# Eight chained attention, memory, feed-forward and expert stages over 4096 tokens

A Trainium2 kernel in Tile, and a series of changes to it. Each change is traced through the code, then its result is given.

The activations of all 4096 tokens stay in SBUF as `X`, 32 tiles of 128 tokens, and eight stages update them in the order of `STAGES` before they are stored at the end. The packed weights of each stage or layer are loaded by DMA into two rotating slots; `load_slot` appends a tile to the list `ready` in the order of `plan`, and `take_slot` removes the oldest one. Most stage bodies are Python generators that `weave` advances in turn, so that the code of several groups or batches is interleaved. TensorE does the projections and transposes into PSUM tiles of the tags `sm` (two slots) and `big` (three slots), and ScalarE, VectorE and GpSimd do the activations, normalisation and residual adds. Tile derives the waits from the tile accesses and gives a slot to a new tile when the earlier one has been released.

## The inputs

The reference program's inputs, by name, type and shape:

~~~text
L0_attn_x: float32 [16, 256, 128]
L0_attn_wq: float32 [128, 128]
L0_attn_bq: float32 [128]
L0_attn_wu: float32 [128, 128]
L0_attn_bu: float32 [128]
L0_ffn_Wqkv: float32 [6, 128, 3072]
L0_ffn_q_scale: float32 [6, 64]
L0_ffn_k_scale: float32 [6, 64]
L0_ffn_Wo: float32 [6, 1024, 128]
L0_ffn_ln_g: float32 [6, 128]
L0_ffn_ln_b: float32 [6, 128]
L0_ffn_W1: float32 [6, 128, 682]
L0_ffn_b1: float32 [6, 682]
L0_ffn_W2: float32 [6, 341, 128]
L0_ffn_b2: float32 [6, 128]
L1_attn_w_attn: float32 [384, 128]
L1_attn_w_proj: float32 [128, 128]
L1_ffn_w_gate: int32 [384, 128]
L1_ffn_w_up: int32 [384, 128]
L1_ffn_w_down: int32 [128, 384]
L2_attn_reg_gate_w: float32 [1, 128]
L2_attn_reg_gate_b: float32 [1]
L2_attn_reg_addr_w: float32 [8, 128]
L2_attn_reg_addr_b: float32 [8]
L2_attn_reg_val_w: float32 [128, 128]
L2_attn_reg_val_b: float32 [128]
L2_attn_reg_q_w: float32 [128, 128]
L2_attn_reg_q_b: float32 [128]
L2_attn_mem_gate_w: float32 [1, 128]
L2_attn_mem_gate_b: float32 [1]
L2_attn_mem_addr_w: float32 [16, 128]
L2_attn_mem_addr_b: float32 [16]
L2_attn_mem_val_w: float32 [128, 128]
L2_attn_mem_val_b: float32 [128]
L2_attn_mem_q_w: float32 [128, 128]
L2_attn_mem_q_b: float32 [128]
L2_attn_comb_w: float32 [128, 384]
L2_attn_comb_b: float32 [128]
L2_attn_ln_g: float32 [128]
L2_attn_ln_b: float32 [128]
L2_ffn_wqkv: float32 [2, 128, 1536]
L2_ffn_q_scale: float32 [2, 64]
L2_ffn_k_scale: float32 [2, 64]
L2_ffn_wo: float32 [2, 512, 128]
L2_ffn_ln_g: float32 [2, 128]
L2_ffn_ln_b: float32 [2, 128]
L2_ffn_w1: float32 [2, 128, 682]
L2_ffn_b1: float32 [2, 682]
L2_ffn_w2: float32 [2, 341, 128]
L2_ffn_b2: float32 [2, 128]
L3_attn_W_basis: float32 [64, 128]
L3_attn_W_v: float32 [128, 128]
L3_attn_b_v: float32 [128]
L3_attn_W_o: float32 [128, 128]
L3_attn_b_o: float32 [128]
L3_ffn_Wr: float32 [128, 8]
L3_ffn_br: float32 [8]
L3_ffn_W1: float32 [8, 128, 512]
L3_ffn_b1: float32 [8, 512]
L3_ffn_W2: float32 [8, 512, 128]
L3_ffn_b2: float32 [8, 128]
~~~

## The kernel

This version passes the check below. Parts that the changes do not touch are left out, as marked.

~~~python
import math
from contextlib import ExitStack
import numpy as np
import concourse.bass as bass
import concourse.tile as tile
from concourse import mybir
from concourse._compat import with_exitstack
F32 = mybir.dt.float32
I32 = mybir.dt.int32
AF = mybir.ActivationFunctionType
ALU = mybir.AluOpType
AX = mybir.AxisListType
P = 128
D = 128
NB, SEQ = 16, 256
NTOK = NB * SEQ
NT = NTOK // P
NG = NTOK // 512
NEG = -1.0e30
EPS = 1e-5
SLOT = 5664
LW1, LW2 = 768, 384
def local_cfg(heads, window, depth):
# ... lines 24 to 32 left out
    return dict(H=heads, W=window, KB=window + 64, depth=depth, at=at, n=off,
                G=1 if heads == 16 else 2, HH=16 if heads == 16 else 8,
                NU=2 if heads == 16 else 1)
LOCAL0 = local_cfg(16, 32, 6)
LOCAL2 = local_cfg(8, 64, 2)
def offsets(parts):
    at, off = {}, 0
    for name, n in parts:
        at[name] = (off, off + n)
        off += n
    assert off <= SLOT, off
    return at, off
A_AT, A_N = offsets((("wq", 512), ("wu", 2048), ("bq", 16), ("bu", D)))
C_AT, C_N = offsets((("wqkv", 384), ("wp", D), ("cos", 8), ("sin", 8)))
M_AT, M_N = offsets((
    ("ws", 26), ("bs", 26), ("wv", 256), ("bv", 256), ("wq", 256), ("bt", 4),
    ("wh", D), ("wr", D), ("wm", D), ("bc", D), ("g", D), ("b", D), ("mask", 1024),
))
E_AT, E_N = offsets((("wb", 64), ("wv", D), ("bv", D), ("wo", D), ("bo", D), ("mask", 512)))
X1_AT, X1_N = offsets((("w1", 4096),))
X2_AT, X2_N = offsets((("w2", 4096), ("b1", 32), ("wr", 8), ("br", 8), ("b2", D), ("iota", 8)))
C_CONST, C_CONST_N = offsets((
# ... lines 55 to 58 left out
STAGES = ("A", "B", "C", "F", "M", "L", "E", "X")
def weave(bodies, width=2, lag=1):
    active, bodies, wait = [], iter(bodies), 0
    more = True
    while True:
        if more and len(active) < width and wait <= 0:
            body = next(bodies, None)
            more = body is not None
            if more:
                active.append(body)
                wait = lag
        wait -= 1
        if not active and not more:
            return
        for body in list(active):
            if next(body, active) is active:
                active.remove(body)
@with_exitstack
def tile_kernel(ctx: ExitStack, tc: tile.TileContext, d, out):
    nc = tc.nc
    mm = nc.tensor.matmul
    cpool = ctx.enter_context(tc.tile_pool(name="cpool", bufs=1))
    slots = ctx.enter_context(tc.tile_pool(name="slots", bufs=2))
    ps = ctx.enter_context(tc.tile_pool(name="ps", bufs=1, space=bass.MemoryType.PSUM))
    def big(name):
        return ps.tile([P, 1024], F32, tag="big", name=name, bufs=3)
    def sm(name):
        return ps.tile([P, 512], F32, tag="sm", name=name, bufs=2)
    X = cpool.tile([P, NT, D], F32, tag="X", name="X")
    Y = cpool.tile([P, NT, D], F32, tag="Y", name="Y")
    cst = cpool.tile([P, C_CONST_N], F32, tag="cst", name="cst")
    def c_(name):
        return cst[:, C_CONST[name][0]:C_CONST[name][1]]
    xv = d["x"].rearrange("(g t p) f -> g p t f", p=P, t=4)
    nc.scalar.dma_start(cst, d["consts"])
    for g in range(NG):
        nc.sync.dma_start(X[:, 4 * g:4 * g + 4, :], xv[g])
    ident = c_("ident")
    half = c_("half")
    plan = []
    for s in STAGES:
        if s == "B":
            plan += [("wl0", l, LOCAL0["n"]) for l in range(LOCAL0["depth"])]
        elif s == "L":
            plan += [("wl2", l, LOCAL2["n"]) for l in range(LOCAL2["depth"])]
        elif s == "X":
            plan += [("wx1", None, X1_N), ("wx2", None, X2_N)]
        else:
            plan += [{"A": ("wa", None, A_N), "C": ("wc", None, C_N), "F": ("wf", None, 1152),
                      "M": ("wm", None, M_N), "E": ("we", None, E_N)}[s]]
    ready = []
    def load_slot():
        if not plan:
            return
        key, l, n = plan.pop(0)
        if key == "wf":
            t = slots.tile([P, SLOT], I32, tag="slot", name="slot_" + key)
        else:
            t = slots.tile([P, SLOT], F32, tag="slot", name=f"slot_{key}_{l}")
        src = d[key] if l is None else d[key][l]
        cut = (n + 3) // 4
        for a in range(0, n, cut):
            e = min(n, a + cut)
            nc.sync.dma_start(t[:, a:e], src[:, a:e])
        ready.append(t)
    def take_slot():
        return ready.pop(0)
    load_slot()
    load_slot()
    def rsqrt(t):
        nc.gpsimd.tensor_tensor(t, t, half.to_broadcast([P, t.shape[1]]), ALU.pow)
    def norm4(pool, src, tag, out_tile=None):
        st = pool.tile([P, 4, 6], F32, tag="ln_st", name="st_" + tag)
        mv = pool.tile([P, 4, 2], F32, tag="ln_mv", name="mv_" + tag)
        rs = pool.tile([P, 4], F32, tag="ln_rs", name="rs_" + tag)
        xn = out_tile
        if xn is None:
            xn = pool.tile([P, 4, D], F32, tag="ln_xn", name="xn_" + tag)
        for t in range(4):
            nc.vector.bn_stats(st[:, t, :], src[:, t, :])
            nc.vector.bn_aggr(mv[:, t, :], st[:, t, :])
        nc.vector.tensor_scalar_add(rs, mv[:, :, 1], EPS)
        rsqrt(rs)
        for t in range(4):
            nc.vector.tensor_scalar(
                xn[:, t, :], src[:, t, :], mv[:, t, 0:1], rs[:, t:t + 1], ALU.subtract, ALU.mult
            )
        return xn
    def transpose4(src4, name):
        pt = sm(name)
        for t in range(4):
            nc.tensor.transpose(pt[:, t * P:(t + 1) * P], src4(t), ident)
        return pt
    def normT(pool, g, tag):
        xn = norm4(pool, X[:, 4 * g:4 * g + 4, :], f"{tag}{g}")
        pt = transpose4(lambda t: xn[:, t, :], f"xnT_{tag}{g}")
        xnT = pool.tile([P, 512], F32, tag="ln_xnT", name=f"xnTs_{tag}{g}")
        nc.scalar.copy(xnT, pt)
        return xn, xnT
    def add_x(g, bias, S=None):
        xg = (X if S is None else S)[:, 4 * g:4 * g + 4, :]
        nc.gpsimd.tensor_tensor(xg, xg, bias.unsqueeze(1).to_broadcast([P, 4, D]), ALU.add)
    def acc_x(g, p4, S=None):
        xg = (X if S is None else S)[:, 4 * g:4 * g + 4, :]
        nc.vector.tensor_tensor(xg, p4.rearrange("p (t f) -> p t f", t=4), xg, ALU.add)
    def softmax(pool, src, shape, scale, tag, mask=None, normalise=True):
        a, k = shape
        s = pool.tile([P, a, k], F32, tag="sm_s", name="s_" + tag, bufs=3)
        mx = pool.tile([P, a], F32, tag="sm_mx", name="mx_" + tag)
        if mask is not None:
            nc.vector.tensor_tensor(s, src, mask.unsqueeze(1).to_broadcast([P, a, k]), ALU.add)
            src = s
        nc.vector.tensor_reduce(mx, src, AX.X, ALU.max)
        nc.vector.tensor_tensor(s, src, mx.unsqueeze(2).to_broadcast([P, a, k]), ALU.subtract)
        nc.scalar.activation(s, s, AF.Exp, scale=scale)
        r = pool.tile([P, a], F32, tag="sm_r", name="r_" + tag)
        nc.vector.tensor_reduce(r, s, AX.X, ALU.add)
        nc.vector.reciprocal(r, r)
        if normalise:
            nc.gpsimd.tensor_tensor(s, s, r.unsqueeze(2).to_broadcast([P, a, k]), ALU.mult)
        return s, r
    def stage_a():
        w = take_slot()
# ... lines 182 to 187 left out
        with tc.tile_pool(name="a1", bufs=1) as a1, tc.tile_pool(name="a2", bufs=3) as a2:
            for sc in range(2):
                xnT = []
                for g in range(4):
                    xn = norm4(a2, X[:, 4 * (4 * sc + g):4 * (4 * sc + g) + 4, :], f"a{sc}{g}")
                    pt = transpose4(lambda t: xn[:, t, :], f"axT{sc}{g}")
                    xs = a1.tile([P, 512], F32, tag=f"xnT{g}", name=f"xnT_{sc}_{g}")
                    nc.scalar.copy(xs, pt)
                    xnT.append(xs)
                    add_x(4 * sc + g, bu)
                QT = a1.tile([P, 512, 16], F32, tag="QT", name=f"QT{sc}")
                OT = a1.tile([P, 512, 16], F32, tag="OT", name=f"OT{sc}")
                for e in range(16):
                    pq = sm(f"pq{sc}_{e}")
                    for g in range(4):
                        mm(pq[32 * g:32 * g + 32, :], lhsT=wq[:, e, :], rhs=xnT[g], start=True, stop=True)
                    if e % 2:
                        nc.vector.tensor_scalar_add(QT[:, :, e], pq, bq[:, e:e + 1])
# ... lines 206 to 208 left out
                OTf = OT.rearrange("p t e -> p (t e)")
                weave((attn_a(a2, QTf[:, 256 * a:256 * a + 256], OTf[:, 256 * a:256 * a + 256], scale, f"{sc}_{a}")
                       for a in range(32)), width=3, lag=2)
                for g in range(4):
                    py = sm(f"py{sc}_{g}")
                    for t in range(4):
                        for e in range(16):
                            mm(py[:, t * P:(t + 1) * P],
                               lhsT=OT[32 * g:32 * g + 8, t * P:(t + 1) * P, e],
                               rhs=wu[32 * g:32 * g + 8, e, :], start=(e == 0), stop=(e == 15))
                    acc_x(4 * sc + g, py)
    def attn_a(pool, q, o, scale, tag):
        pv = sm("pv" + tag)
        for h in range(2):
            nc.tensor.transpose(pv[:, h * P:(h + 1) * P], q[:, h * P:(h + 1) * P], ident)
        V = pool.tile([P, 2, 4, 32], F32, tag="aV", name="aV" + tag)
# ... lines 225 to 242 left out
        qa = pool.tile([P, 256], F32, tag="aQ", name="aQ" + tag)
        nc.scalar.copy(qa, pa[:, 0:256])
        yield
        PT = pool.tile([P, 2, 2, 2, 256], F32, tag="aP", name="aP" + tag)
# ... lines 247 to 264 left out
        r = pool.tile([P, 8], F32, tag="aR", name="aR" + tag)
        nc.vector.reciprocal(r, pof[:, :, 9])
        on = pool.tile([P, 8, 32], F32, tag="aO", name="aO" + tag)
# ... lines 268 to 274 left out
    def stage_local(cfg, sfx):
        with tc.tile_pool(name="l2" + sfx, bufs=2) as l2:
            for g in range(NG):
                norm4(l2, X[:, 4 * g:4 * g + 4, :], f"y{sfx}{g}", Y[:, 4 * g:4 * g + 4, :])
            def layer_bodies(layer):
                w = take_slot()
                tag = f"{sfx}{layer}_"
                at = cfg["at"]
                qs = w[:, at["qs"][0]:at["qs"][1]].rearrange("p (s c) -> p s c", s=2)
                TC = l2.tile([P, 2, 2, 64], F32, tag="TC", name="TC" + tag)
                TS = l2.tile([P, 2, 2, 64], F32, tag="TS", name="TS" + tag)
                for n, (t, base) in enumerate(((TC, "cos"), (TS, "sin"))):
                    nc.gpsimd.tensor_tensor(
                        t.rearrange("p i q e -> p i (q e)"),
                        c_(base + sfx).rearrange("p (i c) -> p i c", i=2),
                        qs[:, n, :].unsqueeze(1).to_broadcast([P, 2, P]), ALU.mult)
                for b in range(NB):
                    if b == 2 and layer:
                        load_slot()
                    yield local_attn(cfg, sfx, l2, w, TC, TS, b, f"{tag}{b}")
                for g in range(NG):
                    yield local_ffn(cfg, l2, w, g, f"{tag}{g}", layer == cfg["depth"] - 1)
            weave((body for layer in range(cfg["depth"]) for body in layer_bodies(layer)), lag=10)
            load_slot()
    def local_attn(cfg, sfx, pool, w, TC, TS, b, tag):
        H, LB, KB, G, HH = cfg["H"], cfg["W"], cfg["KB"], cfg["G"], cfg["HH"]
# ... lines 301 to 307 left out
        xs = pool.tile([P, LB + SEQ], F32, tag="xsT", name="xsT" + tag)
# ... lines 309 to 311 left out
        QT = pool.tile([P, NP, SEQ], F32, tag="QT", name="QT" + tag)
        KT = pool.tile([P, NP, LB + SEQ], F32, tag="KT", name="KT" + tag)
        nc.gpsimd.memset(KT[:, :, 0:LB], 0.0)
        yield
        def project(i, u):
# ... lines 317 to 321 left out
            t1 = pool.tile([P, 1024], F32, tag="t1", name="t1" + t_)
            t2 = pool.tile([P, 1024], F32, tag="t2", name="t2" + t_)
            heads = lambda t: t.rearrange("p (h e) -> p h e", e=64)
            nc.scalar.activation(t2, pq, AF.Square)
            rn = pool.tile([P, 16], F32, tag="rn", name="rn" + t_)
# ... lines 327 to 341 left out
        def turn(i, u, qn):
            for m in range(2):
                pt = transpose4(lambda t: qn[:, 512 * m + P * t:512 * m + P * t + P], f"pqT{tag}_{i}{u}{m}")
                is_k, lo = (u, 4 * m) if G == 1 else (m, 0)
                dst = KT[:, lo:lo + 4, LB + P * i:LB + P * i + P] if is_k else QT[:, lo:lo + 4, P * i:P * i + P]
                nc.scalar.copy(dst, pt.rearrange("p (c t) -> p c t", c=4))
        def values(j):
            pv = big(f"pv{tag}_{j}")
            for c in range(inner // 512):
                mm(pv[0:KB, 512 * c:512 * c + 512], lhsT=xs[:, 64 * j:64 * j + KB],
                   rhs=wqkv[:, 2 * inner + 512 * c:2 * inner + 512 * c + 512], start=True, stop=True)
            vt = pool.tile([P, inner], F32, tag="V", name=f"V{tag}_{j}", bufs=5)
            nc.scalar.copy(vt[0:KB, :], pv[0:KB, 0:inner])
            return vt
# ... lines 356 to 368 left out
        OT = []
# ... lines 370 to 384 left out
        def weights(i, hg, s):
            t_ = f"{tag}_{i}{hg}"
            PT = pool.tile([P, 8, P], F32, tag="PT", name="PT" + t_)
            for r in range(2):
                pt = sm(f"pPT{t_}{r}")
                for c in range(4):
                    nc.tensor.transpose(pt[0:KB, P * c:P * c + P], s[:, 4 * r + c, :], ident)
                nc.scalar.copy(PT[0:KB, 4 * r:4 * r + 4, :], pt[0:KB, :].rearrange("p (c t) -> p c t", c=4))
            return PT
        def read(i, hg, PT):
            if hg == 0:
                OT.append(pool.tile([P, NP, P], F32, tag="OT", name=f"OT{tag}_{i}"))
            pO = sm(f"pO{tag}_{i}{hg}")
            for c in range(4):
                for blk in range(2):
                    for r in range(2):
                        h = 8 * hg + 2 * c + r
                        mm(pO[64 * r:64 * r + 64, P * c + 64 * blk:P * c + 64 * blk + 64],
                           lhsT=V[2 * i + blk][0:KB, 64 * h:64 * h + 64],
                           rhs=PT[0:KB, 4 * r + c, 64 * blk:64 * blk + 64], start=True, stop=True)
            nc.scalar.copy(OT[i][:, 4 * hg:4 * hg + 4, :], pO.rearrange("p (c t) -> p c t", c=4))
        def give(i):
            py = sm(f"py{tag}_{i}")
            for c in range(NP):
                mm(py[:, 0:D], lhsT=OT[i][:, c, :], rhs=wo[:, c, :], start=(c == 0), stop=(c == NP - 1))
            xt = Y[:, 2 * b + i, :]
            nc.vector.tensor_tensor(xt, py[:, 0:D], xt, ALU.add)
# ... lines 412 to 414 left out
        for n, unit in enumerate(units):
# ... lines 416 to 420 left out
            PT = weights(*unit, s)
# ... lines 422 to 428 left out
    def local_ffn(cfg, pool, w, g, tag, is_last):
# ... lines 430 to 442 left out
        xs = pool.tile([P, 4, D], F32, tag="fxs", name="fxs" + tag)
        nc.gpsimd.tensor_copy(xs[:, :, 0:64], Y[:, T0:T0 + 4, 0:64])
        nc.scalar.copy(xs[:, :, 64:128], pz[:, 0:256].rearrange("p (t f) -> p t f", t=4))
        xn = norm4(pool, xs, "f" + tag, xs)
        yield
        pt = transpose4(lambda t: xn[:, t, :], "fT" + tag)
        xnT = pool.tile([P, 512], F32, tag="fxT", name="fxT" + tag)
        nc.vector.tensor_scalar(xnT, pt, w[:, at["g"][0]:at["g"][1]], w[:, at["b"][0]:at["b"][1]],
                                ALU.mult, ALU.add)
        add_x(g, b2, Y)
        yield
        hs = []
        for c in range(3):
            pg = big(f"pg{tag}_{c}")
            mm(pg[:, 0:512], lhsT=w1[:, P * c:P * c + P], rhs=xnT, start=True, stop=True)
            mm(pg[:, 512:1024], lhsT=w1[:, 384 + P * c:384 + P * c + P], rhs=xnT, start=True, stop=True)
            ge = pool.tile([P, 512], F32, tag="fg", name=f"fg{tag}_{c}")
            nc.scalar.activation(ge, pg[:, 512:1024], AF.Gelu, bias=b1[:, 3 + c:4 + c])
            h = pool.tile([P, 512], F32, tag="fh", name=f"fh{tag}_{c}", bufs=4)
            nc.vector.scalar_tensor_tensor(h, pg[:, 0:512], b1[:, c:c + 1], ge, ALU.add, ALU.mult)
            hs.append(h)
            if c:
                yield
        py = sm("fy" + tag)
        for t in range(4):
            for c in range(3):
                mm(py[:, P * t:P * t + P], lhsT=hs[c][:, P * t:P * t + P], rhs=w2[:, c, :],
                   start=(c == 0), stop=(c == 2))
        acc_x(g, py, Y)
        if is_last:
            xg = X[:, 4 * g:4 * g + 4, :]
            nc.gpsimd.tensor_tensor(xg, xg, Y[:, 4 * g:4 * g + 4, :], ALU.add)
    def stage_c():
# ... lines 476 to 482 left out
        with tc.tile_pool(name="c1", bufs=1) as c1, tc.tile_pool(name="c2", bufs=2) as pool:
            RP = []
            for n in range(4):
                t = c1.tile([P, 32, 32], F32, tag=f"RP{n}", name=f"RP{n}")
                nc.gpsimd.memset(t, 0.0)
                RP.append(t)
            def body(g):
                _, xnT = normT(pool, g, "c")
                yield
                for pr in range(2):
                    tag = f"c{g}_{pr}"
                    QK = pool.tile([P, 2, 2, 4, P], F32, tag="QK", name="QK" + tag)
                    V = pool.tile([P, 2, 2, D], F32, tag="V", name="V" + tag)
                    for tt in range(2):
                        t0 = P * (2 * pr + tt)
                        pq = sm(f"pq{tag}{tt}")
                        mm(pq[:, 0:384], lhsT=xnT[:, t0:t0 + P], rhs=wqkv, start=True, stop=True)
                        for c in range(2):
                            mm(pq[64 * c:64 * c + 64, 384:512], lhsT=xnT[:, t0 + 64 * (1 - c):t0 + 64 * (1 - c) + 64],
                               rhs=wqkv[:, 256:384], start=True, stop=True)
                        nc.scalar.copy(V[:, tt], pq[:, 256:512].rearrange("p (s f) -> p s f", s=2))
                        qk = pq[:, 0:256].rearrange("p (h e) -> p h e", e=8)
                        t1 = pool.tile([P, 32, 8], F32, tag="t1", name=f"t1{tag}{tt}")
                        t2 = pool.tile([P, 32, 8], F32, tag="t2", name=f"t2{tag}{tt}")
# ... lines 507 to 510 left out
                        R = RP[2 * (g % 2) + tt]
# ... lines 512 to 521 left out
                    rec = pool.tile([P, 2, 4, 4], F32, tag="rec", name="rec" + tag)
                    for gp in range(2):
# ... lines 524 to 540 left out
                        PT = pool.tile([P, 8, P], F32, tag="PT", name=f"PT{tag}{gp}")
                        for m in range(2):
                            pt = transpose4(lambda c: sf[:, 512 * m + P * c:512 * m + P * c + P], f"pPT{tag}{gp}{m}")
                            nc.vector.tensor_copy(PT[:, 4 * m:4 * m + 4, :], pt.rearrange("p (c t) -> p c t", c=4))
                        yield
                        for j in range(2):
                            for tt in range(2):
                                for q2 in range(2):
# ... lines 549 to 555 left out
                    on = pool.tile([P, 2, D], F32, tag="on", name="on" + tag)
# ... lines 557 to 560 left out
                            nc.vector.tensor_tensor(
                                onv[:, tt, :, r, :, :], pOv[:, r, tt, :, :, :],
                                recv[:, tt, :, r, :].unsqueeze(3).to_broadcast([P, 2, 4, 8]), ALU.mult)
                    yield
                    pt = sm("poT" + tag)
                    for tt in range(2):
                        nc.tensor.transpose(pt[:, P * tt:P * tt + P], on[:, tt, :], ident)
                    oT = pool.tile([P, 256], F32, tag="oT", name="oT" + tag)
                    nc.scalar.copy(oT, pt[:, 0:256])
                    yield
                    py = sm("py" + tag)
                    for tt in range(2):
                        mm(py[:, P * tt:P * tt + P], lhsT=oT[:, P * tt:P * tt + P], rhs=wp, start=True, stop=True)
                    xt = X[:, 4 * g + 2 * pr:4 * g + 2 * pr + 2, :]
                    nc.vector.tensor_tensor(xt, py[:, 0:256].rearrange("p (t f) -> p t f", t=2), xt, ALU.add)
            weave((body(g) for g in range(NG)), lag=7)
            load_slot()
    def stage_f():
        wi = take_slot()
        with tc.tile_pool(name="f1", bufs=1) as f1, tc.tile_pool(name="f2", bufs=2) as pool:
            w = f1.tile([P, 1152], F32, tag="wf", name="wf")
            nc.vector.tensor_scalar_mul(w, wi[:, 0:1152], float(np.float32(1.0 / 127.0)))
            wd = w[:, 768:1152].rearrange("p (c o) -> p c o", o=D)
            def body(g):
                _, xnT = normT(pool, g, "f")
                yield
                h = pool.tile([P, 3, 512], F32, tag="h", name=f"Fh{g}")
                for c in range(3):
                    pg = big(f"Fg{g}_{c}")
                    for s in range(2):
                        mm(pg[:, 512 * s:512 * s + 512], lhsT=w[:, 384 * s + P * c:384 * s + P * c + P], rhs=xnT,
                           start=True, stop=True)
                    sl = pool.tile([P, 512], F32, tag="sl", name=f"Fs{g}_{c}")
                    nc.scalar.activation(sl, pg[:, 0:512], AF.Silu)
                    nc.vector.tensor_tensor(h[:, c, :], pg[:, 512:1024], sl, ALU.mult)
                    yield
                py = sm(f"Fy{g}")
                for t in range(4):
                    for c in range(3):
                        mm(py[:, P * t:P * t + P], lhsT=h[:, c, P * t:P * t + P], rhs=wd[:, c, :],
                           start=(c == 0), stop=(c == 2))
                acc_x(g, py)
            weave((body(g) for g in range(NG)), lag=2)
            load_slot()
    def small_softmax(pool, t, n, k, tag, scale=1.0):
        mx = pool.tile([P, n], F32, tag=f"ss{k}", name="ssm" + tag)
        bc = lambda: mx.unsqueeze(2).to_broadcast([P, n, k])
        nc.vector.tensor_reduce(mx, t, AX.X, ALU.max)
        nc.vector.tensor_tensor(t, t, bc(), ALU.subtract)
        nc.scalar.activation(t, t, AF.Exp, scale=scale)
        nc.vector.tensor_reduce(mx, t, AX.X, ALU.add)
        nc.vector.reciprocal(mx, mx)
        nc.vector.tensor_tensor(t, t, bc(), ALU.mult)
    def stage_m():
        w = take_slot()
        W = {k: w[:, a:e] for k, (a, e) in M_AT.items()}
        scale = D ** -0.5
        cols = ((0, 8), (8, 24))
        rows = ((0, 8), (32, 48))
        with tc.tile_pool(name="m1", bufs=1) as m1, tc.tile_pool(name="m2", bufs=3) as pool:
            XN = Y
            HT = []
            L = m1.tile([P, NT, 2], F32, tag="L", name="L")
            GA = m1.tile([P, NT, 8], F32, tag="GA", name="GA")
            GB = m1.tile([P, NT, 16], F32, tag="GB", name="GB")
            for g in range(NG):
                xn = norm4(pool, X[:, 4 * g:4 * g + 4, :], f"m{g}", XN[:, 4 * g:4 * g + 4, :])
                pt = transpose4(lambda t: xn[:, t, :], f"mT{g}")
                ht = m1.tile([P, 512], F32, tag=f"HT{g}", name=f"HT{g}")
                nc.scalar.copy(ht, pt)
# ... lines 631 to 638 left out
            nc.scalar.activation(L, L, AF.Sigmoid, scale=5.0)
            small_softmax(m1, GA, NT, 8, "ga")
            small_softmax(m1, GB, NT, 16, "gb")
            for n, (t, k) in enumerate(((GA, 8), (GB, 16))):
                nc.vector.tensor_tensor(t, t, L[:, :, n:n + 1].to_broadcast([P, NT, k]), ALU.mult)
            weave((mem_batch(pool, W, XN, HT[b // 2][:, 256 * (b % 2):256 * (b % 2) + 256],
                             (GA, GB), cols, rows, scale, b) for b in range(NB)), width=3, lag=3)
            load_slot()
    def mem_batch(pool, W, XN, hT, GS, cols, rows, scale, b):
# ... lines 648 to 651 left out
        V = pool.tile([P, 2, 256], F32, tag="V", name="V" + tag)
# ... lines 653 to 658 left out
        VQ = pool.tile([P, 4, 256], F32, tag="VQ", name="VQ" + tag)
# ... lines 660 to 667 left out
        A = pool.tile([P, 2, 2, 256], F32, tag="A", name="A" + tag)
        nc.vector.tensor_tensor(A.rearrange("p r i t -> p (r i t)"), pA, W["mask"], ALU.mult)
        yield
        pw = sm("pw" + tag)
# ... lines 672 to 678 left out
        for r in range(2):
            k = cols[r][1] - cols[r][0]
            wt = pool.tile([P, 2, k], F32, tag=f"w{r}", name=f"w{r}{tag}")
# ... lines 682 to 691 left out
        GT = pool.tile([48, 512], F32, tag="GT", name="GT" + tag)
# ... lines 693 to 700 left out
                mm(pBv[:, r, i, :], lhsT=GT[a:e, P * i:P * i + P], rhs=GT[a:e, 256:512], start=True, stop=True)
        B = pool.tile([P, 2, 2, 256], F32, tag="B", name="B" + tag)
        nc.vector.tensor_tensor(B.rearrange("p r i t -> p (r i t)"), pB, W["mask"], ALU.mult)
        yield
        pr = sm("pr" + tag)
        for r in range(2):
            for i in range(2):
                mm(pr[:, 256 * r:256 * r + 256], lhsT=V[:, i, P * r:P * r + P], rhs=B[:, r, i, :],
                   start=(i == 0), stop=(i == 1))
        R = pool.tile([P, 2, 256], F32, tag="R", name="R" + tag)
        nc.scalar.copy(R.rearrange("p r t -> p (r t)"), pr)
        yield
        hb = pool.tile([P, 2, D], F32, tag="hb", name="hb" + tag)
        nc.gpsimd.tensor_tensor(hb, XN[:, 2 * b:2 * b + 2, :], W["bc"].unsqueeze(1).to_broadcast([P, 2, D]), ALU.add)
        pc = sm("pc" + tag)
# ... lines 716 to 721 left out
        st = pool.tile([P, 2, 6], F32, tag="st", name="st" + tag)
        mv = pool.tile([P, 2, 2], F32, tag="mv", name="mv" + tag)
        rs = pool.tile([P, 2], F32, tag="rs", name="rs" + tag)
# ... lines 725 to 736 left out
    def stage_e():
        w = take_slot()
        W = {k: w[:, a:e] for k, (a, e) in E_AT.items()}
        with tc.tile_pool(name="e2", bufs=3) as pool:
            def body(g):
                _, xnT = normT(pool, g, "e")
                add_x(g, W["bo"])
                yield
                for bb in range(2):
                    tag = f"e{g}_{bb}"
                    hT = xnT[:, 256 * bb:256 * bb + 256]
                    pl = sm("pl" + tag)
                    mm(pl[0:64, 0:256], lhsT=W["wb"], rhs=hT, start=True, stop=True)
                    lat = pool.tile([64, 256], F32, tag="lat", name="lat" + tag)
                    nc.scalar.copy(lat, pl[0:64, 0:256])
                    pv = sm("pv" + tag)
                    for i in range(2):
                        mm(pv[:, P * i:P * i + P], lhsT=hT[:, P * i:P * i + P], rhs=W["wv"], start=True, stop=True)
                    V = pool.tile([P, 2, D], F32, tag="V", name="V" + tag)
                    nc.vector.tensor_tensor(V, pv[:, 0:256].rearrange("p (i f) -> p i f", i=2),
                                            W["bv"].unsqueeze(1).to_broadcast([P, 2, D]), ALU.add)
                    yield
                    pS = sm("pS" + tag)
                    for i in range(2):
                        mm(pS[:, 256 * i:256 * i + 256], lhsT=lat[:, P * i:P * i + P], rhs=lat, start=True, stop=True)
                    s = pool.tile([P, 2, 256], F32, tag="s", name="s" + tag)
                    nc.vector.tensor_tensor(s.rearrange("p i k -> p (i k)"), pS, W["mask"], ALU.add)
                    mx = pool.tile([P, 2], F32, tag="mx", name="mx" + tag)
                    nc.vector.tensor_reduce(mx, s, AX.X, ALU.max)
                    sb = pool.tile([P, 2], F32, tag="sb", name="sb" + tag)
                    nc.vector.tensor_scalar_mul(mx, mx, -0.125)
                    for i in range(2):
                        nc.scalar.activation(s[:, i, :], s[:, i, :], AF.Exp, bias=mx[:, i:i + 1], scale=0.125,
                                             accum_out=sb[:, i:i + 1])
                    nc.vector.reciprocal(sb, sb)
                    for i in range(2):
                        nc.vector.tensor_scalar_mul(s[:, i, :], s[:, i, :], sb[:, i:i + 1])
                    yield
                    pt = transpose4(lambda n: s[:, n // 2, P * (n % 2):P * (n % 2) + P], "pT" + tag)
                    PT = pool.tile([P, 4, P], F32, tag="PT", name="PT" + tag)
                    nc.vector.tensor_copy(PT.rearrange("p n q -> p (n q)"), pt)
                    yield
                    pY = sm("pY" + tag)
                    for i in range(2):
                        for k in range(i + 1):
                            mm(pY[:, P * i:P * i + P], lhsT=V[:, k, :], rhs=PT[:, 2 * i + k, :],
                               start=(k == 0), stop=(k == i))
                    yT = pool.tile([P, 256], F32, tag="yT", name="yT" + tag)
                    nc.scalar.copy(yT, pY[:, 0:256])
                    yield
                    po = sm("po" + tag)
                    for i in range(2):
                        mm(po[:, P * i:P * i + P], lhsT=yT[:, P * i:P * i + P], rhs=W["wo"], start=True, stop=True)
                    xt = X[:, 4 * g + 2 * bb:4 * g + 2 * bb + 2, :]
                    nc.vector.tensor_tensor(xt, po[:, 0:256].rearrange("p (i f) -> p i f", i=2), xt, ALU.add)
            weave((body(g) for g in range(NG)), width=3, lag=3)
            load_slot()
    def stage_x():
        s1 = take_slot()
        s2 = take_slot()
        w1 = s1[:, 0:4096].rearrange("p (e f) -> p e f", e=8)
        W = {k: s2[:, a:e] for k, (a, e) in X2_AT.items()}
        w2 = W["w2"].rearrange("p (e c o) -> p e c o", e=8, c=4)
        with tc.tile_pool(name="x2", bufs=2) as pool:
            def body(g):
                tag = f"x{g}"
                _, xnT = normT(pool, g, "x")
                bc = lambda t, n=8: t.unsqueeze(2).to_broadcast([P, 4, n])
                yield
                pl = sm("pl" + tag)
                plv = pl[:, 0:32].rearrange("p (t e) -> p t e", t=4)
                for t in range(4):
                    mm(plv[:, t, :], lhsT=xnT[:, P * t:P * t + P], rhs=W["wr"], start=True, stop=True)
                pe = pool.tile([P, 4, 8], F32, tag="pe", name="pe" + tag)
                nc.vector.tensor_tensor(pe, plv, W["br"].unsqueeze(1).to_broadcast([P, 4, 8]), ALU.add)
                mx = pool.tile([P, 4], F32, tag="mx", name="mx" + tag)
                sb = pool.tile([P, 4], F32, tag="sb", name="sb" + tag)
# ... lines 814 to 824 left out
                nc.vector.tensor_reduce(sb, pe, AX.X, ALU.min)
                nc.vector.tensor_tensor(pe, pe, bc(sb), ALU.is_equal)
                nc.vector.tensor_tensor(pe, pe, bc(mx), ALU.mult)
                yield
                pg = sm("pg" + tag)
                for t in range(4):
                    mm(pg[0:8, P * t:P * t + P], lhsT=pe[:, t, :], rhs=ident, start=True, stop=True)
                cT = pool.tile([8, 512], F32, tag="cT", name="cT" + tag)
                nc.scalar.copy(cT, pg[0:8, :])
                yield
                pb = sm("pb" + tag)
                for t in range(4):
                    mm(pb[:, P * t:P * t + P], lhsT=cT[:, P * t:P * t + P], rhs=W["b2"][0:8, :], start=True, stop=True)
                acc_x(g, pb)
                for e in range(8):
                    h = pool.tile([P, 4, 512], F32, tag="h", name=f"h{tag}_{e}")
                    for c2 in range(2):
                        ph = big(f"ph{tag}_{e}{c2}")
                        for k in range(2):
                            c = 2 * c2 + k
                            mm(ph[:, 512 * k:512 * k + 512], lhsT=w1[:, e, P * c:P * c + P], rhs=xnT,
                               start=True, stop=True)
                            b1 = W["b1"][:, 4 * e + c:4 * e + c + 1]
                            if k:
                                nc.vector.tensor_scalar(h[:, c, :], ph[:, 512:1024], b1, 0.0, ALU.add, ALU.max)
                            else:
                                nc.scalar.activation(h[:, c, :], ph[:, 0:512], AF.Relu, bias=b1)
                    yield
                    py = sm(f"py{tag}_{e}")
                    for t in range(4):
                        for c in range(4):
                            mm(py[:, P * t:P * t + P], lhsT=h[:, c, P * t:P * t + P], rhs=w2[:, e, c, :],
                               start=(c == 0), stop=(c == 3))
                    for t in range(4):
                        xt = X[:, 4 * g + t, :]
                        nc.vector.scalar_tensor_tensor(xt, py[:, P * t:P * t + P], pe[:, t, e:e + 1], xt,
                                                       ALU.mult, ALU.add)
            weave((body(g) for g in range(NG)), lag=6)
    stages = {"A": stage_a, "B": lambda: stage_local(LOCAL0, "0"), "C": stage_c, "F": stage_f,
              "M": stage_m, "L": lambda: stage_local(LOCAL2, "2"), "E": stage_e, "X": stage_x}
    for s in STAGES:
# ... lines 866 to 868 left out
    ov = out.rearrange("(g t p) f -> g p t f", p=P, t=4)
    for g in range(NG):
        nc.sync.dma_start(ov[g], X[:, 4 * g:4 * g + 4, :])
def pad_to(a, axis, n):
    w = [(0, 0)] * a.ndim
    w[axis] = (0, n - a.shape[axis])
    return np.pad(a, w)
def rows(a):
    a = np.asarray(a).reshape(-1)
    return np.broadcast_to(a, (P, a.size))
def rotary(n, window):
    f = np.float32
    half = np.arange(0, 64, 2, dtype=f)
    inv = f(1.0) / f(10000.0) ** (half / f(64))
    t = np.arange(n, dtype=f)
    fr = (t[:, None] * inv[None, :]).astype(f)
    base = (half + f(0.4 * 64)) / f(1.4 * 64)
    power = (t - f(n // 2)) / f(window // 2)
    sc = base.astype(np.float64)[None, :] ** power.astype(np.float64)[:, None]
    cos, sin = np.cos(fr.astype(np.float64)), np.sin(fr.astype(np.float64))
    cos, sgn = np.concatenate([cos, cos], -1), np.concatenate([-sin, sin], -1)
    sc = np.concatenate([sc, sc], -1)
    both = lambda a: np.stack([a * sc, a / sc], 1).reshape(2, P, 128).transpose(1, 0, 2).reshape(P, 256)
    return both(cos).astype(f), both(sgn).astype(f)
def band(window):
    p = np.arange(P)
    m = np.zeros((P, 2, window + 64), np.float32)
    for i in range(2):
        q = P * i + p
        k = (64 * (q // 64) - window)[:, None] + np.arange(window + 64)[None, :]
        ok = (k >= 0) & (k <= q[:, None]) & (q[:, None] <= k + window)
        m[:, i, :] = np.where(ok, 0.0, NEG)
    return m.reshape(P, -1)
def constants():
    f = np.float32
    c = np.zeros((P, C_CONST_N), f)
    def put(name, a):
        c[:, C_CONST[name][0]:C_CONST[name][1]] = a
# ... lines 907 to 912 left out
    for sfx, window in (("0", 32), ("2", 64)):
        cos, sin = rotary(SEQ, window)
        put("cos" + sfx, cos)
        put("sin" + sfx, sin)
        put("mask" + sfx, band(window))
    return c
def pack(parts, at, n):
    f = np.zeros((P, n), next(iter(parts.values())).dtype)
    for k, a in parts.items():
        f[:, at[k][0]:at[k][1]] = np.asarray(a).reshape(P, -1)
    return f
def pack_local(cfg, z, pre, wqkv, wo):
    out = []
# ... lines 926 to 939 left out
def arrange(z):
# ... lines 941 to 946 left out
    o["wa"] = pack({"wq": wq, "wu": np.tile(wu, (4, 1, 1)), "bq": np.tile(bq, (4, 1)),
# ... lines 948 to 958 left out
    o["wc"] = pack({
        "wqkv": z["L1_attn_w_attn"].T, "wp": z["L1_attn_w_proj"].T,
        "cos": np.tile(np.concatenate([cos, cos], 1), (2, 1)).astype(f),
        "sin": np.tile(np.concatenate([sin, -sin], 1), (2, 1)).astype(f),
# ... lines 963 to 1000 left out
def kernel(**inputs):
# ... lines 1002 to 1005 left out
    for name, a in arrange({k: np.asarray(v) for k, v in inputs.items()}).items():
        arrays[f"in_{name}"] = a
        aps[name] = nc.dram_tensor(f"in_{name}", a.shape, mybir.dt.from_np(a.dtype), kind="ExternalInput").ap()
    out = nc.dram_tensor("out_0", (NTOK, D), F32, kind="ExternalOutput").ap()
# ... lines 1010 to 1014 left out
~~~

## The check

Each version is built for the chip and then run in the instruction-level simulator with its race detector on. The run must end, and the outputs must be finite and agree with the reference within bounds. A version can fail by a data race (a PSUM bank conflict among them), a semaphore race, a deadlock, NaN or inf, wrong values, a read of memory that it has not written, or a refusal by the build. The simulator fills memory that was never written with NaN and refuses most reads of bytes that still belong to an earlier tile. Tile gives a tile its slot at its first write; tiles of one tag take their slots in the order in which the code first writes them, while other ready work may be reordered; a deadlock over slots is found when the kernel is built.

## Change 1, to the kernel above

~~~diff
--- before.py
+++ after.py
@@ -542,7 +542,6 @@
                         for m in range(2):
                             pt = transpose4(lambda c: sf[:, 512 * m + P * c:512 * m + P * c + P], f"pPT{tag}{gp}{m}")
                             nc.vector.tensor_copy(PT[:, 4 * m:4 * m + 4, :], pt.rearrange("p (c t) -> p c t", c=4))
-                        yield
                         for j in range(2):
                             for tt in range(2):
                                 for q2 in range(2):
@@ -561,19 +560,16 @@
                             nc.vector.tensor_tensor(
                                 onv[:, tt, :, r, :, :], pOv[:, r, tt, :, :, :],
                                 recv[:, tt, :, r, :].unsqueeze(3).to_broadcast([P, 2, 4, 8]), ALU.mult)
-                    yield
                     pt = sm("poT" + tag)
                     for tt in range(2):
                         nc.tensor.transpose(pt[:, P * tt:P * tt + P], on[:, tt, :], ident)
                     oT = pool.tile([P, 256], F32, tag="oT", name="oT" + tag)
                     nc.scalar.copy(oT, pt[:, 0:256])
-                    yield
                     py = sm("py" + tag)
                     for tt in range(2):
                         mm(py[:, P * tt:P * tt + P], lhsT=oT[:, P * tt:P * tt + P], rhs=wp, start=True, stop=True)
                     xt = X[:, 4 * g + 2 * pr:4 * g + 2 * pr + 2, :]
                     nc.vector.tensor_tensor(xt, py[:, 0:256].rearrange("p (t f) -> p t f", t=2), xt, ALU.add)
-            weave((body(g) for g in range(NG)), lag=7)
             load_slot()
     def stage_f():
         wi = take_slot()
~~~

The change removes three `yield` statements from `body` in `stage_c`, together with the `weave` call that stands before `load_slot()`. Two things are to be checked: whether the tiles `pt` and `py` of tag `sm` are released in an order that lets the next ones be written, and whether `body(g)` is still run for every `g`, so that `X` receives the output of stage C.

Inside `body`, each `pt` of the printed loop over `m` is read by the `nc.vector.tensor_copy` into `PT`. The later `pt`, named `"poT" + tag`, is filled by two transposes and last read by `nc.scalar.copy(oT, pt[:, 0:256])`. Only then is `py` first written, and the add into `xt` reads it. In code order each of these `sm` tiles has its last read before the next one is written, so the two slots would not close a circle of waits.

That order matters only if the code is traced. `body` still holds the `yield` after `_, xnT = normT(pool, g, "c")`, so it is a generator function whose definition emits nothing. Its only caller was `weave((body(g) for g in range(NG)), lag=7)`. Now `load_slot()` follows the definition directly, and `body` is a local name of `stage_c` that nothing uses.

With `NG` = 8 and two trips of `pr`, sixteen adds into `X[:, 4 * g + 2 * pr:4 * g + 2 * pr + 2, :]` are absent. They covered all 32 token tiles. The memsets of `RP` and the slot load still happen, so the build ends and every later stage works on an `X` without the output of stage C.

Verdict: it gives wrong values.

Result: the version gave wrong values.

~~~text
output 0 (16, 256, 128): relative error 2.310e-01 (under 2e-2 is asked for); farthest at (1, 76, 88): 840.7079467773438 for 36.71414566040039
~~~

## Change 2, to the kernel above

~~~diff
--- before.py
+++ after.py
@@ -701,7 +701,6 @@
                 mm(pBv[:, r, i, :], lhsT=GT[a:e, P * i:P * i + P], rhs=GT[a:e, 256:512], start=True, stop=True)
         B = pool.tile([P, 2, 2, 256], F32, tag="B", name="B" + tag)
         nc.vector.tensor_tensor(B.rearrange("p r i t -> p (r i t)"), pB, W["mask"], ALU.mult)
-        yield
         pr = sm("pr" + tag)
         for r in range(2):
             for i in range(2):
@@ -709,7 +708,6 @@
                    start=(i == 0), stop=(i == 1))
         R = pool.tile([P, 2, 256], F32, tag="R", name="R" + tag)
         nc.scalar.copy(R.rearrange("p r t -> p (r t)"), pr)
-        yield
         hb = pool.tile([P, 2, D], F32, tag="hb", name="hb" + tag)
         nc.gpsimd.tensor_tensor(hb, XN[:, 2 * b:2 * b + 2, :], W["bc"].unsqueeze(1).to_broadcast([P, 2, D]), ALU.add)
         pc = sm("pc" + tag)
@@ -737,11 +735,12 @@
     def stage_e():
         w = take_slot()
         W = {k: w[:, a:e] for k, (a, e) in E_AT.items()}
-        with tc.tile_pool(name="e2", bufs=3) as pool:
-            def body(g):
-                _, xnT = normT(pool, g, "e")
+        mask = W["mask"].rearrange("p (i k) -> p i k", i=2)
+        with tc.tile_pool(name="e2", bufs=2) as pool:
+            for g in range(NG):
+                xn, xnT = normT(pool, g, "e")
                 add_x(g, W["bo"])
-                yield
+                py = None
                 for bb in range(2):
                     tag = f"e{g}_{bb}"
                     hT = xnT[:, 256 * bb:256 * bb + 256]
@@ -755,7 +754,6 @@
                     V = pool.tile([P, 2, D], F32, tag="V", name="V" + tag)
                     nc.vector.tensor_tensor(V, pv[:, 0:256].rearrange("p (i f) -> p i f", i=2),
                                             W["bv"].unsqueeze(1).to_broadcast([P, 2, D]), ALU.add)
-                    yield
                     pS = sm("pS" + tag)
                     for i in range(2):
                         mm(pS[:, 256 * i:256 * i + 256], lhsT=lat[:, P * i:P * i + P], rhs=lat, start=True, stop=True)
~~~

The change removes two `yield` statements from `mem_batch`, gives pool `e2` two buffers, and writes `body` of `stage_e` as a loop in `stage_e` itself, without two of its `yield` statements. Two things are to be checked: whether three woven `mem_batch` bodies still share the two `sm` slots without deadlock, and whether calling `stage_e` executes its loop, `take_slot` and `load_slot`.

In `mem_batch`, four matmuls fill `pr`, and `nc.scalar.copy(R.rearrange("p r t -> p (r t)"), pr)` reads it before `pc` is written. One deleted `yield` stood before `pr`, the other after that copy, so `pr` was never held across another body's turn and is not now.

In `stage_e` the loop now belongs to the function itself, yet three `yield` lines remain: before `pt`, after the copy into `PT` and after the copy into `yT`. `stage_e` is thus a generator function, and calling it runs nothing: no `take_slot`, no loop, no `load_slot`. The remaining `weave` line names a `body` that no longer exists, but it is never reached.

`ready` is first in, first out, so the `we` tile stays at its head. `stage_x` takes it as `s1` and the `wx1` tile as `s2`. The latter has `X1_N` = 4096 columns written, while `X2_AT` puts `wr` at 4128 to 4136. The matmuls into `plv` read `W["wr"]` there, in columns this tile never wrote, of a slot that earlier tiles used. `w1` wants 4096 columns of a tile with 1088 columns written, but is read later in the code.

Verdict: it reads memory that it has not written, or goes out of bounds.

Result: the version read memory that it had not written, or went out of bounds.

~~~text
RuntimeError: Attempt to read data for sbuf tensor slot_wx1_None_60414 (id: 6092) accessed memory that's potentially conflicting with
  - slot_wl0_5_32989 (line 117, id: 3197)
~~~

## Change 3, to the kernel above

~~~diff
--- before.py
+++ after.py
@@ -798,11 +798,10 @@
         W = {k: s2[:, a:e] for k, (a, e) in X2_AT.items()}
         w2 = W["w2"].rearrange("p (e c o) -> p e c o", e=8, c=4)
         with tc.tile_pool(name="x2", bufs=2) as pool:
-            def body(g):
+            for g in range(NG):
                 tag = f"x{g}"
-                _, xnT = normT(pool, g, "x")
+                xn, xnT = normT(pool, g, "x")
                 bc = lambda t, n=8: t.unsqueeze(2).to_broadcast([P, 4, n])
-                yield
                 pl = sm("pl" + tag)
                 plv = pl[:, 0:32].rearrange("p (t e) -> p t e", t=4)
                 for t in range(4):
@@ -825,13 +824,11 @@
                 nc.vector.tensor_reduce(sb, pe, AX.X, ALU.min)
                 nc.vector.tensor_tensor(pe, pe, bc(sb), ALU.is_equal)
                 nc.vector.tensor_tensor(pe, pe, bc(mx), ALU.mult)
-                yield
                 pg = sm("pg" + tag)
                 for t in range(4):
                     mm(pg[0:8, P * t:P * t + P], lhsT=pe[:, t, :], rhs=ident, start=True, stop=True)
                 cT = pool.tile([8, 512], F32, tag="cT", name="cT" + tag)
                 nc.scalar.copy(cT, pg[0:8, :])
-                yield
                 pb = sm("pb" + tag)
                 for t in range(4):
                     mm(pb[:, P * t:P * t + P], lhsT=cT[:, P * t:P * t + P], rhs=W["b2"][0:8, :], start=True, stop=True)
@@ -849,7 +846,6 @@
                                 nc.vector.tensor_scalar(h[:, c, :], ph[:, 512:1024], b1, 0.0, ALU.add, ALU.max)
                             else:
                                 nc.scalar.activation(h[:, c, :], ph[:, 0:512], AF.Relu, bias=b1)
-                    yield
                     py = sm(f"py{tag}_{e}")
                     for t in range(4):
                         for c in range(4):
@@ -859,7 +855,6 @@
                         xt = X[:, 4 * g + t, :]
                         nc.vector.scalar_tensor_tensor(xt, py[:, P * t:P * t + P], pe[:, t, e:e + 1], xt,
                                                        ALU.mult, ALU.add)
-            weave((body(g) for g in range(NG)), lag=6)
     stages = {"A": stage_a, "B": lambda: stage_local(LOCAL0, "0"), "C": stage_c, "F": stage_f,
               "M": stage_m, "L": lambda: stage_local(LOCAL2, "2"), "E": stage_e, "X": stage_x}
     for s in STAGES:
~~~

The change turns the woven `body` of `stage_x` into a plain loop over `g`, removing the `yield` statements shown and the `weave` call. Two things are to be checked: whether calling `stage_x` executes the loop for every `g`, with no `yield` left in the function, and whether the tiles of tags `h`, `big` and `sm` are released in program order before their slots are written again.

The printed `body` has four `yield` lines: after `bc`, after the product with `bc(mx)`, after the copy into `cT`, and after the `ph` passes. All four are deleted with the `def` and the `weave` call, so the statements belong to `stage_x`, and its call traces them for `g` = 0 to 7. `tag`, `xn` and `xnT` are rebound on each trip. `bc` uses only its arguments and the constant `P`, and the lambda inside `normT` is consumed before `normT` returns, so no trip sees another group's tile.

Tag `sm` has two slots. The `pt` of `normT` is copied to `xnT` before `pl` is written, `pl` is read into `pe` before `pg` is written, `pg` is copied to `cT` before `pb`, `acc_x` reads `pb` before the first `py`, and four `scalar_tensor_tensor` calls read each `py` before the next. Tag `big` has three slots, and each `ph` is read within its own trip of `c2`. Each `h` is last read by sixteen matmuls into `py`, before the next `h` is written. `xnT` and `pe` are last read at `e` = 7, before the next group starts. Every slot wait therefore points to earlier code and can end.

Verdict: it passes the check.

Result: the version passed the check.
